# A change to a kernel

A Trainium2 kernel in raw Bass. Each change is traced through the code before it is run; then its result is given, and at the end why.

## The inputs

From the reference program:

~~~python
kernel_name = 'mk_xattn_ffn_d1_seqx_r2_0e7031'
~~~

The reference program's inputs, by name, type and shape:

~~~text
x: float32 [16, 256, 512]
ctx_1024: float32 [16, 256, 512]
L0_xattn_wq: float32 [512, 512]
L0_xattn_wk: float32 [512, 512]
L0_xattn_wv: float32 [512, 512]
L0_xattn_wo_w: float32 [512, 512]
L0_xattn_wo_b: float32 [512]
L0_ffn_W_in: float32 [512, 2048]
L0_ffn_b_in: float32 [2048]
L0_ffn_W_out: float32 [2048, 512]
L0_ffn_b_out: float32 [512]
~~~

## The kernel

This version passes the check below. Parts that the changes do not touch are left out, as marked.

~~~python
from contextlib import ExitStack
import numpy as np
import concourse.bass as bass
from concourse import mybir
ACT = mybir.ActivationFunctionType
ALU = mybir.AluOpType
AX_X = mybir.AxisListType.X
F32 = mybir.dt.float32
F32R = mybir.dt.float32r
BF16 = mybir.dt.bfloat16
F16 = mybir.dt.float16
I32 = mybir.dt.int32
ABSMAX = bass.bass_isa.ReduceOp.absmax
P = 128
NB, S, D = 16, 256, 512
H, DK = 16, 32
FF = 2048
TOK = NB * S
KC = D // P
NC4 = H // KC
WINDOW = 128
STACK = P // DK
MROW = 3 * DK
SLOTS = 8
HOT = DK + NC4 - 1
FC = FF // P
TT = 512
NT = TOK // TT
SUB = TT // P
KEPT = 2
SPILT = NT - KEPT
EPS = 1e-5
SCORE_SCALE = float(np.sqrt(DK))
CONSTS = 3
TABLES = 4
QMIN = 1e-8
MAGIC = 1.5 * 2.0 ** 23
NEG = float(np.finfo(np.float32).min)
LOADS = 8
RSQRT_SEED = float(0x5F3759DF)
LN1_OPS = 9
LN1_STATS = 5
def folded(a, axis):
    return np.concatenate(np.split(a, 2, axis)[:1] + [np.flip(np.split(a, 2, axis)[1], axis)], axis)
def constants():
# ... lines 46 to 55 left out
    hot = np.tile((np.arange(HOT) % NC4 == NC4 - 1).astype(np.float32), (P, 1))
# ... lines 57 to 62 left out
def build(nc, t):
# ... lines 64 to 66 left out
    x1_d = nc.dram_tensor("x1_scratch", [TOK, D], F32, kind="Internal").ap()
# ... lines 68 to 70 left out
    den_d = nc.dram_tensor("den_scratch", [P // NC4, NC4 * S], F32, kind="Internal").ap()
    hid_d = nc.dram_tensor("hidden_scratch", [SPILT * FC, P, TT], F32, kind="Internal").ap()
    win_rows = t["winT"].rearrange("(j p) d -> j p d", p=P)
    wout_rows = t["wout"].rearrange("(j p) d -> j p d", p=P)
    with ExitStack() as ctx:
        def sem(name):
            return ctx.enter_context(nc.semaphore(name))
        def sb(name, shape, dt=F32, where=ctx):
            return where.enter_context(nc.sbuf_tensor(name, shape, dt))
# ... lines 80 to 82 left out
        ln2_r = sb("ln2_r", [P, 2 * NB])
# ... lines 84 to 120 left out
        neg_max = sb("neg_max", [P, 2, P], F32, pa)
# ... lines 122 to 128 left out
        veps2 = roped[:, 0, 0:2 * NB]
        nt_t2 = roped[:, 1, 0:2 * NB]
# ... lines 131 to 133 left out
        pb = ExitStack()
        xq = sb("xq", [P, 2, SUB, D], F32, pb)
        wout_int = sb("wout_int", [P, FC, D], BF16, pb)
        h_kept = sb("h_kept", [P, KEPT * FC, TT], F32, pb)
# ... lines 138 to 154 left out
        pb.close()
        bank = [ctx.enter_context(nc.psum_tensor(f"bank{i}", [P, 512], F32)) for i in range(8)]
        ring = bank[0:2]
        third = [bank[i] for i in (0, 1, 6, 0, 1, 6, 0, 1, 0, 1, 2, 0, 1, 2, 0, 1)]
        before = [max([m for m in range(n) if third[m] is third[n]], default=None) for n in range(H)]
        kv_bank = bank[2:4]
        q_bank = bank[4:6]
        pv_bank = bank[6:8]
        x_bank = [bank[4], bank[6]]
        den_bank = q_bank[1]
        share = probs[:, 0:2].rearrange("p n k q -> p (n k q)")
        c_in, rope_in, ident_in, pick_in, b_out_in = (sem(n) for n in ("c_in", "rope_in", "ident_in", "pick_in", "b_out_in"))
        w_in = {n: sem("in_" + n) for n in ("wk", "wq", "wv", "wo")}
        wk_in = [w_in["wk"], sem("in_wk_second")]
        w_hi_done, w_lo_done, const_done, sel_done = sem("w_hi_done"), sem("w_lo_done"), sem("const_done"), sem("sel_done")
        ctx_in, xln_in, xres_in, win_in, x1_out = (sem(n) for n in ("ctx_in", "xln_in", "xres_in", "win_in", "x1_out"))
        ln1_chain, ln1_root, ln1_norm = sem("ln1_chain"), sem("ln1_root"), sem("ln1_norm")
        ln2_chain, y2_done, dmax_done = sem("ln2_chain"), sem("y2_done"), sem("dmax_done")
        ln2_first, ln2_end = sem("ln2_first"), sem("ln2_end")
        xt_mm, xt_hi, xt_lo = sem("xt_mm"), sem("xt_hi"), sem("xt_lo")
        ot_hi, ot_lo = sem("ot_hi"), sem("ot_lo")
        c_hi, c_lo = sem("c_hi"), sem("c_lo")
        v_mm, o_mm, v_done = sem("v_mm"), sem("o_mm"), sem("v_done")
        qk_mm = {n: sem(n + "_mm") for n in ("q", "k")}
        rope_step = {n: sem(f"rope_{n}_step") for n in ("q", "k")}
        hi_done = {n: sem(n + "_hi_done") for n in ("q", "k")}
        lo_done = {n: sem(n + "_lo_done") for n in ("q", "k")}
        stacked = {n: [sem(f"{n}_stacked{i}") for i in range(NC4)] for n in ("q", "k")}
        max_stacked = [sem(f"max_stacked{i}") for i in range(1, NC4)]
        s_mm, max_done, msplit, mT_mm, mT_done = (sem(n) for n in ("s_mm", "max_done", "msplit", "mT_mm", "mT_done"))
        st_mm, exp_done, p_ready, pv_mm = sem("st_mm"), sem("exp_done"), sem("p_ready"), sem("pv_mm")
        den_mm, den_done, den_out, share_in, share_mm, oT_out, onorm = (
            sem(n) for n in ("den_mm", "den_done", "den_out", "share_in", "share_mm", "oT_out", "onorm"))
        xres_b, res_done = sem("xres_b"), sem("res_done")
        wq_chain, wt_mm, wt_done = sem("wq_chain"), sem("wt_mm"), sem("wt_done")
        a_done = sem("a_done")
        passed, idle_done = sem("passed"), sem("idle_done")
# ... lines 192 to 206 left out
        ROPE_OPS = 6
        WQ_OPS = 7
        WO_OPS = 8
        AHEAD = 2
        LN2_OPS = 6
        FIRST_OPS = 13
        MAX_COPIES = 2
        STAGED = 16 * (STACK - 1)
        STACKS = {"k": k_st, "q": q_st}
        def steps(e, step):
            step(0, 0, False, False, True, True)
            step(1, 1, False, True, True, True)
            for b in range(2, NB - 2):
                step(b, b % 2, True, True, True, True)
            step(NB - 2, 0, True, True, True, False)
            step(NB - 1, 1, True, True, False, False)
        def wait(e, s, value):
            if isinstance(value, int) and value <= 0:
                return
            e.wait_ge(s, value)
        def chain(e, s, base, separate=False):
            n = [0]
            def link(ins):
                n[0] += 1
                ins.then_inc(s, 1)
                e.wait_ge(s, base + n[0])
                if separate:
                    apart(e)
            link.count = n
            return link
        def rsqrt_seed(dve, link, v, r):
            link(dve.tensor_scalar(r.bitcast(I32), v.bitcast(I32), 1, None, ALU.logical_shift_right))
            link(dve.tensor_scalar(r.bitcast(I32), r.bitcast(I32), -1.0, RSQRT_SEED, ALU.mult, ALU.add))
        def rsqrt(dve, link, v, r, tmp, rounds=3):
            for _ in range(rounds):
                link(dve.tensor_tensor(tmp, r, r, ALU.mult))
                link(dve.scalar_tensor_tensor(out=tmp, in0=tmp, scalar=-0.5, in1=v, op0=ALU.mult, op1=ALU.mult))
                link(dve.scalar_tensor_tensor(out=r, in0=tmp, scalar=1.5, in1=r, op0=ALU.add, op1=ALU.mult))
        def apart(e):
            e.sem_inc(passed, 1)
# ... lines 247 to 254 left out
        def _(sp):
            def load_ctx(j):
                wait(sp, c_lo, KC * j)
                sp.dma_start(ctx_raw[:], ctx_cols[:, :, bass.ds(j * S, S)]).then_inc(ctx_in, 16)
            def load_xln(j):
                wait(sp, xt_mm, 2 * j)
                sp.dma_start(x_ln[:], x_rows[bass.ds(j, 1)].rearrange("o p s d -> p (o s) d")).then_inc(xln_in, 16)
            def load_xres(j):
                wait(sp, x1_out, 16 * j)
                apart(sp)
                wait(sp, y2_done, 2 * j)
                sp.dma_start(x_res[:], x_rows[bass.ds(j, 1)].rearrange("o p s d -> p (o s) d")).then_inc(xres_in, 16)
            def store_x1(j):
                sp.wait_ge(res_done, 2 * j + 2)
                sp.dma_start(x1_rows[bass.ds(j, 1)].rearrange("o p s d -> p (o s) d"), x_res[:]).then_inc(x1_out, 16)
            def load_win(j):
                wait(sp, wq_chain, WQ_OPS * j)
                sp.dma_start(w_raw[:], win_rows[bass.ds(j, 1)].rearrange("o p d -> p (o d)")).then_inc(win_in, 16)
            def stack_group(n, j, i):
                rows = slice(DK * i, DK * (i + 1))
                if i == 0:
                    sp.wait_ge(lo_done[n], KC * (j + 1))
                    apart(sp)
                wait(sp, st_mm, H * (j - 1) + KC * (i + 1))
                for r, part in enumerate({"k": (part_hi, part_lo, part_hi), "q": (part_hi, part_hi, part_lo)}[n]):
                    sp.dma_start(STACKS[n][DK * r:DK * (r + 1), KC * i:KC * (i + 1)].bitcast(F32),
                                 part[n][rows].bitcast(F32)).then_inc(stacked[n][i], 16)
            def stack_max(b):
                sp.wait_ge(mT_done, MAX_COPIES * b + 1)
                for i in range(1, NC4):
                    sp.dma_start(q_st[MROW:P, KC * i:KC * (i + 1)].bitcast(F32),
                                 q_st[MROW:P, 0:1].bitcast(F32).to_broadcast([P - MROW, KC, S])).then_inc(max_stacked[i - 1], 16)
            def load_xq(n, par):
                wait(sp, qt_mm, n - 1)
                sp.dma_start(xq[:, par], x1_tiles[bass.ds(n, 1)].rearrange("o p u d -> p (o u) d")).then_inc(b_in_sem[par], 16)
# ... lines 290 to 308 left out
            def stack_part(n, i, r, part):
                sp.dma_start(STACKS[n][DK * r:DK * (r + 1), KC * i:KC * (i + 1)].bitcast(F32),
                             part[n][DK * i:DK * (i + 1)].bitcast(F32)).then_inc(stacked[n][i], 16)
# ... lines 312 to 367 left out
            def load_wout(j, par):
                wait(sp, wo_chain, WO_OPS * (j - 1))
                sp.dma_start(wo_raw[:, par], wout_rows[bass.ds(j, 1)].rearrange("o p d -> p (o d)")).then_inc(wo_raw_in[par], 16)
            def store_hidden(n):
                for f in range(FC):
                    sp.wait_ge(gelu_done, FC * n + f + 1)
                    sp.dma_start(hid_d[bass.ds(FC * n + f, 1)].rearrange("o p t -> p (o t)"), h_ring[:, f % 4]).then_inc(h_out[f % 4], 16)
            def tile_b(n, par, spilt, more):
                load_wout(2 * n, 0)
                load_wout(2 * n + 1, 1)
                if spilt:
                    store_hidden(n)
                if more:
                    load_xq(n + 2, par)
# ... lines 382 to 388 left out
            def load_xc(i, par, tile):
                wait(sp, qt_mm, NT)
                wait(sp, y_done, SUB * (i - 1))
                sp.dma_start(xq[:, par], x1_tiles[bass.ds(tile, 1)].rearrange("o p u d -> p (o u) d")).then_inc(xc_in[par], 16)
            def store_y(i, u, tile):
                sp.wait_ge(y_done, SUB * i + u + 1)
                sp.dma_start(out_tiles[tile, :, u], o_out[:, u % 2]).then_inc(y_out[u % 2], 16)
            def load_hidden(n, f):
                sp.dma_start(h_ring[:, f % LOADS], hid_d[FC * n + f]).then_inc(h_in[f % LOADS], 16)
            def tile_of(i):
                return SPILT + i if i < KEPT else i - KEPT
# ... lines 400 to 418 left out
            for q in y_out:
                sp.wait_ge(q, 16 * NT * SUB // 2)
        @block.tensor
        def _(pe):
            def split3(out, lhs, rhs, first, last):
                (l_hi, l_lo), (r_hi, r_lo) = lhs, rhs
                pe.matmul(out, l_hi, r_hi, start=first, stop=False)
                pe.matmul(out, l_hi, r_lo, start=False, stop=False)
                return pe.matmul(out, l_lo, r_hi, start=False, stop=last)
            def x_transposes(j, s):
                if s == 0:
                    pe.wait_ge(ln1_norm, 2 * j + 2)
                    wait(pe, wt_done, j - 1)
                    wait(pe, rope_step["q"], ROPE_OPS * j)
                elif j == 1:
                    pe.wait_ge(v_done, 1)
                else:
                    wait(pe, oT_out, 2 * j - 3)
                for c in range(KC):
                    mm = pe.transpose(x_bank[s][:, c * P:(c + 1) * P], x_ln[:, s, c * P:(c + 1) * P], ident[:])
                mm.then_inc(xt_mm, 1)
            def v_tile(j, s, chunks=range(KC)):
# ... lines 441 to 450 left out
                if chunks[-1] == KC - 1:
                    mm.then_inc(v_mm, 1)
            def qk_tile(j, which, half, cols=(0, 1)):
                src = (t_hi, t_lo) if which == "q" else (cT_hi, cT_lo)
                if cols[0] == 1:
# ... lines 456 to 499 left out
            def scores(b, n):
                if n % KC == 0:
                    for name in ("k", "q"):
                        pe.wait_ge(stacked[name][n // KC], STAGED * (b + 1))
                if n < 2:
                    wait(pe, exp_done, H * b)
                else:
                    pe.wait_ge(max_done, 2 * (H * b + n - 1))
                for qb in range(2):
                    mm = pe.matmul(ring[n % 2][:, qb * S:(qb + 1) * S], q_st[0:MROW, n, qb * P:(qb + 1) * P],
                                   k_st[0:MROW, n], start=True, stop=True)
                mm.then_inc(s_mm, 1)
            def max_transposes(b, has_proj):
                pe.wait_ge(msplit, 2 * (b + 1))
                if has_proj:
                    pe.wait_ge(v_done, 2 * (b + 2))
                else:
                    pe.wait_ge(oT_out, 2 * b)
                for qb in range(2):
                    mm = pe.transpose(pv_bank[1][:, qb * P:(qb + 1) * P], neg_max[:, qb], ident[:])
                mm.then_inc(mT_mm, 1)
            def scores_t(b, n, has_o, has_proj):
                if n in (0, 2):
                    pe.wait_ge(mT_done, MAX_COPIES * b + n // 2 + 1)
                elif n % KC == 0:
                    pe.wait_ge(max_stacked[n // KC - 1], 16 * (b + 1))
                if n < 2:
                    pe.wait_ge(max_done, 2 * H * (b + 1))
                elif n == 10 and has_o:
                    pe.wait_ge(res_done, 2 * (b - 1) + 1)
                elif n == 10:
                    pe.wait_ge(rope_step["k"], ROPE_OPS * (b + 2))
                elif n == 2 and has_proj:
                    pe.wait_ge(v_done, 2 * (b + 2) - 1)
                elif n == 2:
                    pe.wait_ge(oT_out, 2 * b - 1)
                if before[n] is not None:
                    pe.wait_ge(exp_done, H * b + before[n] + 1)
                for kb in range(2):
                    mm = pe.matmul(third[n][:, kb * S:(kb + 1) * S], k_st[:, n, kb * P:(kb + 1) * P],
                                   q_st[:, n], start=True, stop=True)
                mm.then_inc(st_mm, 1)
# ... lines 542 to 555 left out
            def denominators(b, i, kb, has_proj):
                if i == 0 and kb == 0:
                    wait(pe, den_done, b)
                    if has_proj:
                        pe.wait_ge(rope_step["q"], ROPE_OPS * (b + 2))
                one_hot = hot[:, NC4 - 1 - i:NC4 - 1 - i + DK]
                for c in range(KC):
                    n = KC * i + c
                    mm = pe.matmul(den_bank[DK * c:DK * (c + 1), 0:S], one_hot, probs[:, n % SLOTS, kb],
                                   start=i == 0 and kb == 0, stop=i == NC4 - 1 and kb == 1)
                if kb == 1:
                    mm.then_inc(den_mm, 1)
            def clump(b, par, i, has_proj):
                for kb in range(2):
                    weighted(b, par, i, kb)
                for kb in range(2):
                    denominators(b, i, kb, has_proj)
            def w_transposes(b, has_proj):
                pe.wait_ge(wq_chain, WQ_OPS * (b + 1))
                if has_proj:
                    pe.wait_ge(rope_step["q"], ROPE_OPS * (b + 2))
                else:
                    pe.wait_ge(wt_done, b)
                dst = q_bank[0][:].bitcast(BF16)
                for c in range(KC):
                    mm = pe.transpose(dst[:, c * P:(c + 1) * P], w_q[:, c * P:(c + 1) * P], ident_b[:])
                mm.then_inc(wt_mm, 1)
            def keep_busy(out, count):
                for _ in range(count):
                    pe.matmul(out[:, 0:S], idle_b[:, 0:P], idle_b, start=True, stop=True)
# ... lines 586 to 607 left out
            LAG = 2 * KC - 1
            def step(b, par, has_c, has_o, has_proj, has_xt):
                tiles = [[] for _ in range(H)]
                heavy = o_products(b - 1, has_proj) if has_o else iter(())
                def some(count):
                    for _ in range(count):
                        next(heavy, None)
                if has_proj:
                    tiles[1] += [lambda: qk_tile(b + 1, "k", 0)]
                    tiles[3] += [lambda: x_transposes(b + 1, 0), lambda: x_transposes(b + 1, 1), lambda: qk_tile(b + 1, "k", 1, (0,))]
                    tiles[5] += [lambda: qk_tile(b + 1, "k", 1, (1,)), lambda: v_tile(b + 1, 0, range(2))]
                    tiles[7] += [lambda: v_tile(b + 1, 0, range(2, KC)), lambda: qk_tile(b + 1, "q", 0, (0,))]
                    tiles[9] += [lambda: qk_tile(b + 1, "q", 0, (1,)), lambda: qk_tile(b + 1, "q", 1, (0,))]
                    tiles[11] += [lambda: qk_tile(b + 1, "q", 1, (1,))]
                    tiles[12] += [lambda: v_tile(b + 1, 1, range(1))]
                    tiles[13] += [lambda: v_tile(b + 1, 1, range(1, 2))]
                    tiles[14] += [lambda: v_tile(b + 1, 1, range(2, 3))]
                    tiles[15] += [lambda: v_tile(b + 1, 1, range(3, KC))]
                tiles[14] += [lambda: some(0)]
                for n in range(H):
                    scores(b, n)
                    for tile in tiles[n]:
                        tile()
                some(7)
                max_transposes(b, has_proj)
                some(4)
                for n, count in enumerate((1, 2, 2, 2, 1, 1, 1, 0, 1, 1, 0, 0, 1, 0, 0, 0)):
                    scores_t(b, n, has_o, has_proj)
                    some(count)
                    if n in (7, 11, 15):
                        clump(b, par, n // KC - 1, has_proj)
                assert next(heavy, "none") == "none"
                w_transposes(b, has_proj)
                clump(b, par, NC4 - 1, has_proj)
            steps(pe, step)
            def last_shares():
                pe.wait_ge(pick_in, 16)
                pe.wait_ge(exp_done, H * NB)
                for s in range(2):
                    pe.wait_ge(den_done, NB + s)
                    for i in range(NC4):
                        mm = pe.matmul(ring[s][:, i * P:(i + 1) * P], pick[:, i], den_r[:, s * P:(s + 1) * P],
                                       start=True, stop=True)
                    mm.then_inc(share_mm, 1)
            def last_products():
                j = NB - 1
                pe.wait_ge(w_lo_done, 5)
                pe.wait_ge(res_done, 2 * j)
                for s in range(2):
                    tok = slice(s * P, (s + 1) * P)
                    pe.wait_ge(ot_hi, 2 * j + s + 1)
                    for c in range(KC):
# ... lines 660 to 667 left out
            def first_tile():
                pe.wait_ge(z_done, SUB)
                pe.wait_ge(wt_done, NB)
                pe.wait_ge(oT_out, 2 * NB)
                pe.wait_ge(den_done, NB + 1)
                for u in range(SUB):
                    for c in range(KC):
                        mm = pe.transpose(bank[4 + c][:, u * P:(u + 1) * P], xq[:, 0, u, c * P:(c + 1) * P], ident[:])
                mm.then_inc(qt_mm, 1)
# ... lines 677 to 681 left out
            def q_transposes(n, par):
                for u in range(SUB):
                    pe.wait_ge(z_round, SUB * n + u + 1 - SUB)
                    if u == 0:
                        wait(pe, qt_lo, KC * n)
                        wait(pe, qt_hi, KC * n)
                    for c in range(KC):
                        mm = pe.transpose(bank[4 + c][:, u * P:(u + 1) * P], xq[:, par, u, c * P:(c + 1) * P], ident[:])
                mm.then_inc(qt_mm, 1)
            def hidden_chunk(n, par, f):
                wait(pe, gelu_done, FC * n + f - 3)
                for c in range(KC):
                    if f == 0:
                        pe.wait_ge(qt_lo, KC * n + c + 1)
                    for part in (qT_hi, qT_lo):
                        mm = pe.matmul(bank[f % 4][:], win_int[:, c, f * P:(f + 1) * P], part[:, par, c],
                                       start=c == 0 and part is qT_hi, stop=c == KC - 1 and part is qT_lo)
                mm.then_inc(h_mm, 1)
            def first_chunks():
                for c in range(KC):
                    pe.wait_ge(qt_hi, c + 1)
                    for f in range(4):
                        pe.matmul(bank[f][:], win_int[:, c, f * P:(f + 1) * P], qT_hi[:, 0, c], start=c == 0, stop=False)
                for f in range(4):
                    for c in range(KC):
                        if f == 0:
                            pe.wait_ge(qt_lo, c + 1)
                        mm = pe.matmul(bank[f][:], win_int[:, c, f * P:(f + 1) * P], qT_lo[:, 0, c], start=False, stop=c == KC - 1)
                    mm.then_inc(h_mm, 1)
            def tile_b(n, par, more, begun=0):
                for f in range(begun, FC):
                    hidden_chunk(n, par, f)
                    if f == 9 and more:
                        q_transposes(n + 1, 1 - par)
# ... lines 716 to 726 left out
            def tile_c(i, par, opening=False, closing=False):
                def product(f, u, part):
                    return pe.matmul(bank[4 * par + u][:], part[:, f % 4, u * P:(u + 1) * P], wout_int[:, f],
                                     start=f == 0 and part is g_hi, stop=f == FC - 1 and part is g_lo)
                def both(f):
                    pe.wait_ge(ghi_done, FC * i + f + 1)
                    pe.wait_ge(glo_done, FC * i + f + 1)
                wait(pe, y_done, SUB * (i - 1))
                for f in range(FC - 4 if closing else FC):
                    if opening and f == 0:
# ... lines 737 to 766 left out
        def _(act):
            def split_hi(which, j, src=roped):
                act.wait_ge(rope_step[which], ROPE_OPS * (j + 1))
                for i in range(NC4):
                    wait(act, stacked[which][i], STAGED * j)
                act.copy(part_hi[which][:], src[:]).then_inc(hi_done[which], 1)
            def ctx_hi(j):
                act.wait_ge(ctx_in, 16 * (j + 1))
                wait(act, v_mm, 2 * j)
                act.copy(cT_hi[:], ctx_raw[:]).then_inc(c_hi, 1)
            def root1(j):
                act.wait_ge(ln1_chain, LN1_OPS * j + LN1_STATS)
                act.activation(nt_t[:], veps[:], ACT.Ln).then_inc(ln1_root, 1)
                act.wait_ge(ln1_root, 2 * j + 1)
                act.activation(rstd[:], nt_t[:], ACT.Exp, scale=-0.5).then_inc(ln1_root, 1)
            def norm1(j):
                act.wait_ge(ln1_chain, LN1_OPS * (j + 1))
                for s in range(2):
                    act.activation(x_ln[:, s], x_ln[:, s], ACT.Identity, bias=nmr[:, s:s + 1],
                                   scale=rstd[:, s:s + 1]).then_inc(ln1_norm, 1)
            def lead(src, s, done):
                act.copy(t_hi[:, :, s * P:(s + 1) * P], src[s][:].rearrange("p (c t) -> p c t", c=KC)).then_inc(done, 1)
            def xt_lead(j, s):
                act.wait_ge(xt_mm, 2 * j + s + 1)
                lead(x_bank, s, xt_hi)
            def oT_copy(j, half):
                act.wait_ge(pv_mm, NC4 * j + 2 * (half + 1))
                if half == 0:
                    wait(act, ot_lo, 2 * j)
                act.copy(oT[:, 2 * half:2 * half + 2].rearrange("p i t -> p (i t)"), pv_bank[half][:]).then_inc(oT_out, 1)
            def ot_lead(j, s, has_q):
                act.wait_ge(onorm, 2 * (j + 1) if j < NB - 1 else 2 * j + s + 1)
                if s == 0 and has_q:
                    act.wait_ge(qk_mm["q"], 2 * (j + 3))
                tok = slice(s * P, (s + 1) * P)
                act.copy(t_hi[:, :, tok], oT[:, :, tok]).then_inc(ot_hi, 1)
            def v_copy(j, par, s):
                act.wait_ge(v_mm, 2 * j + s + 1)
                act.copy(v_sb[:, par, s], pv_bank[s][:].rearrange("p (h d) -> p h d", h=H)).then_inc(v_done, 1)
            def centre(j, s):
                act.wait_ge(ln2_chain, LN2_OPS * j + 3 * s + 2)
                if s == 0:
                    wait(act, dmax_done, 2 * j - 1)
                act.activation(rt[:, s].rearrange("p c t -> p (c t)"), x_res[:, s], ACT.Identity, bias=mv[:, 1, s, 0:1], scale=-1.0).then_inc(y2_done, 1)
            def max_copy(b, i, c=slice(0, KC)):
                act.wait_ge(mT_mm, b + 1)
                act.copy(q_st[MROW:P, KC * i + c.start:KC * i + c.stop, :],
                         pv_bank[1][MROW:P, 0:S].rearrange("p (o t) -> p o t", o=1).to_broadcast([P - MROW, c.stop - c.start, S])).then_inc(mT_done, 1)
            def softmax_exp(b, n):
                act.wait_ge(st_mm, H * b + n + 1)
                if n % KC == 0:
                    wait(act, den_mm, NC4 * b + n // KC - 1)
                act.activation(probs[:, n % SLOTS].rearrange("p k q -> p (k q)"), third[n][:], ACT.Exp,
                               scale=SCORE_SCALE).then_inc(exp_done, 1)
            def first_tile(u):
                act.wait_ge(b_in_sem[0], 16)
                act.wait_ge(ln2_first, FIRST_OPS)
                act.activation(xq[:, 0, u], xq[:, 0, u], ACT.Identity, bias=ln2_b[:, u:u + 1],
                               scale=ln2_r[:, u:u + 1]).then_inc(z_done, 1)
            def store_sums(j):
                act.wait_ge(den_done, j + 1)
                act.dma_start(den_d.rearrange("m (i s) -> (m i) s", s=S), den_r).then_inc(den_out, 16)
            def spread_shares(j):
                act.wait_ge(den_out, 16 * (j + 1))
                rows = den_d.rearrange("m (o e) -> m o e", o=1).to_broadcast([P // NC4, NC4, NC4 * S])
                act.dma_start(share, rows).then_inc(share_in, 16)
            def weight_hi(n):
                act.wait_ge(w_in[n], 16)
                act.copy(w_hi[n][:], weight_stage[n]).then_inc(w_hi_done, 1)
            def wk_hi(half):
                act.wait_ge(wk_in[half], 16)
                e = slice(half * S, (half + 1) * S)
                act.copy(w_hi["wk"][:, :, e], weight_stage["wk"][:, :, e]).then_inc(w_hi_done, 1)
# ... lines 840 to 858 left out
            def step(b, par, has_c, has_o, has_proj, has_xt):
# ... lines 860 to 875 left out
                if has_xt:
                    ctx_hi(b + 2)
                max_copy(b, 0, slice(0, 2))
                max_copy(b, 0, slice(2, KC))
                for n in range(H):
                    softmax_exp(b, n)
                    if n == 6 and has_proj:
                        split_hi("q", b + 1)
                    if n == 10 and has_xt:
                        root1(b + 2)
                    if n in (8, 9, 10, 11) and not has_proj:
                        first_tile(n - 8)
                oT_copy(b, 0)
                if has_o:
                    centre(b - 1, 0)
                    centre(b - 1, 1)
                oT_copy(b, 1)
                act.wait_ge(wt_mm, b + 1)
                act.copy(win_int[:, :, bass.ds(b * P, P)],
                         q_bank[0][:].bitcast(BF16)[:, 0:D].rearrange("p (c f) -> p c f", c=KC)).then_inc(wt_done, 1)
            steps(act, step)
            ot_lead(NB - 1, 0, False)
            ot_lead(NB - 1, 1, False)
            centre(NB - 1, 0)
            centre(NB - 1, 1)
            act.wait_ge(y2_done, 2 * NB)
            act.drain().then_inc(a_done, 1)
            act.wait_ge(a_done, 4)
            act.wait_ge(bset, 4)
            def scale_tile(n, par):
                act.wait_ge(b_in_sem[par], 8 * n + (16 if par == 0 else 8))
                for u in range(SUB):
                    col = bass.ds(SUB * n + u, 1)
                    act.activation(xq[:, par, u], xq[:, par, u], ACT.Identity, bias=x_b[:, col],
                                   scale=x_a[:, col]).then_inc(z_done, 1)
            def lead(n, par):
                act.wait_ge(qt_mm, n + 1)
                for c in range(KC):
                    act.copy(qT_hi[:, par, c], bank[4 + c][:]).then_inc(qt_hi, 1)
            def tile_b(n, par, spilt, more):
                for f in range(FC):
                    act.wait_ge(h_mm, FC * n + f + 1)
                    if spilt:
                        if f < 4:
                            wait(act, h_out[f], 64 * n)
                            wait(act, hmax_done, FC * n + f - 3)
                        else:
                            act.wait_ge(h_out[f % 4], 64 * n + 16 * (f // 4))
                            act.wait_ge(hmax_done, FC * n + f - 3)
                        dst = h_ring[:, f % 4]
                    else:
                        dst = h_kept[:, (n - SPILT) * FC + f]
                    act.activation(dst, bank[f % 4][:], ACT.Gelu, bias=b_in[:, f:f + 1],
                                   scale=g_scale[:, f:f + 1]).then_inc(gelu_done, 1)
                    if f == 4 and more:
                        if par == 0:
# ... lines 932 to 936 left out
            for c in range(KC):
                act.activation(qT_hi[:, 0, c], bank[4 + c][:], ACT.Identity, scale=tiny[:, 4:5]).then_inc(qt_hi, 1)
            act.activation(h_int[:, KC - 1], bank[4 + KC - 1][:], ACT.Identity, bias=magic_c[:], scale=tiny[:, 4:5]).then_inc(z_magic_act, 1)
            act.wait_ge(bset, 6)
            tile_b(0, 0, True, True)
# ... lines 942 to 948 left out
            def lead_c(i, f):
                act.wait_ge(g_done, FC * i + f + 1)
                if f >= 4:
                    act.wait_ge(y_mm, FC * i + f - 3)
                else:
                    wait(act, y_mm, FC * i + f - 3)
                act.copy(g_hi[:, f % 4], h_int[:, f % 4]).then_inc(ghi_done, 1)
            def scale_c(i, f, src, spilt):
                if spilt:
                    act.wait_ge(h_in[f % LOADS], 16 * (FC // LOADS) * src + 16 * (f // LOADS) + 16)
                wait(act, glo_done, FC * i + f - 3)
                wait(act, ghi_done, FC * i + f - 3)
                chunk = h_ring[:, f % LOADS] if spilt else h_kept[:, FC * src + f]
                act.activation(h_int[:, f % 4], chunk, ACT.Identity, bias=magic_c[:], scale=tiny[:, 5:6]).then_inc(hint_done, 1)
            def tile_c(i, src, spilt, following):
                opening = isinstance(i, int) and i == 0
                for f in range(FC):
                    if opening:
                        lead_c(i, f)
                    if f + AHEAD < FC:
                        scale_c(i, f + AHEAD, src, spilt)
                    elif following:
                        scale_c(i + 1, f + AHEAD - FC, *following)
                    if not opening:
                        lead_c(i, f)
            for f in range(AHEAD):
                scale_c(0, f, 0, False)
            for i in range(KEPT):
                tile_c(i, i, False, (i + 1, False) if i + 1 < KEPT else (0, True))
            with act.Fori(0, SPILT - 1) as i:
                tile_c(KEPT + i, i, True, (i + 1, True))
            tile_c(NT - 1, SPILT - 1, True, None)
        @block.vector
        def _(dve):
            def moments(link, src, which, s):
                link(dve.bn_stats(bn[:, which, s], src[:, s]))
                apart(dve)
                link(dve.bn_aggr(mv[:, which, s], bn[:, which, s]))
            def ln1_stats(j):
                dve.wait_ge(xln_in, 16 * (j + 1))
                link = chain(dve, ln1_chain, LN1_OPS * j)
                moments(link, x_ln, 0, 0)
                moments(link, x_ln, 0, 1)
                link(dve.tensor_scalar(veps[:], mv[:, 0, :, 1], EPS, None, ALU.add))
                assert link.count[0] == LN1_STATS
            def ln1_finish(j):
                dve.wait_ge(ln1_root, 2 * (j + 1))
                wait(dve, ln1_norm, 2 * j)
                link = chain(dve, ln1_chain, LN1_OPS * j + LN1_STATS)
                rsqrt(dve, link, veps[:], rstd[:], nt_t[:], 1)
                link(dve.scalar_tensor_tensor(out=nmr[:], in0=mv[:, 0, :, 0], scalar=-1.0, in1=rstd[:],
                                              op0=ALU.mult, op1=ALU.mult))
                assert link.count[0] == LN1_OPS - LN1_STATS
            def ln2_moments(j, s):
                dve.wait_ge(res_done, 2 * j + s + 1)
                link = chain(dve, ln2_chain, LN2_OPS * j + 3 * s)
                moments(link, x_res, 1, s)
                link(dve.tensor_copy(ln2_mv[:, bass.ds(2 * j + s, 1)], mv[:, 1, s:s + 1]))
            def largest(j, s):
                dve.wait_ge(y2_done, 2 * j + s + 1)
                dve.tensor_reduce(dmax[:, bass.ds(2 * j + s, 1)], rt[:, s].rearrange("p c t -> p (c t)"), AX_X, ALU.max,
                                  apply_absolute_value=True).then_inc(dmax_done, 1)
            def ln2_scales(link, cols):
                v, r, tmp = veps2[:, cols], ln2_r[:, cols], nt_t2[:, cols]
                link(dve.tensor_scalar(v, ln2_mv[:, cols, 1], EPS, None, ALU.add))
                rsqrt_seed(dve, link, v, r)
                yield
                rsqrt(dve, link, v, r, tmp)
                link(dve.scalar_tensor_tensor(out=ln2_b[:, cols], in0=ln2_mv[:, cols, 0], scalar=-1.0,
                                              in1=r, op0=ALU.mult, op1=ALU.mult))
            def first_tile():
                link = chain(dve, ln2_first, 0)
                for _ in ln2_scales(link, slice(0, SUB)):
                    pass
                assert link.count[0] == FIRST_OPS
            def residual(j, s):
                dve.wait_ge(o_mm, 2 * j + s + 1)
                if s == 0:
                    dve.wait_ge(xres_b, 2 * (j + 1))
                dve.tensor_tensor(x_res[:, s], kv_bank[s][:], x_res[:, s], ALU.add).then_inc(res_done, 1)
            def row_maxima(b, n):
                dve.wait_ge(s_mm, H * b + n + 1)
                apart(dve)
                for qb in range(2):
                    sc = ring[n % 2][:, qb * S:(qb + 1) * S]
                    dve.tensor_tensor_reduce(sc, sc, mask[:, (1 - qb) * P:(1 - qb) * P + S], 1.0, NEG, ALU.add, ALU.max,
                                             row_max[:, qb, n:n + 1]).then_inc(max_done, 1)
            def split_max(b):
                dve.wait_ge(max_done, 2 * H * (b + 1))
                dve.tensor_scalar(neg_max[:, :, MROW:MROW + H].bitcast(F32R), row_max[:], -1.0, None, ALU.mult).then_inc(msplit, 1)
                dve.wait_ge(msplit, 2 * b + 1)
                dve.scalar_tensor_tensor(out=neg_max[:, :, MROW + H:P].bitcast(F32R), in0=row_max[:], scalar=-1.0,
                                         in1=neg_max[:, :, MROW:MROW + H], op0=ALU.mult, op1=ALU.subtract).then_inc(msplit, 1)
            def rotate(j, which, half, dst=roped, first=False):
                base = ROPE_OPS * j + 3 * half
                a, b = (z[:].rearrange("p (c s) -> p c s", c=2) for z in (q_bank if which == "q" else kv_bank))
                cos, sin = rope[:, 0], rope[:, 1]
                s = rope_step[which]
                if half == 0:
                    dve.wait_ge(qk_mm[which], 2 * (j + 1))
                    if which == "k":
                        wait(dve, lo_done["q"], KC * j)
                        wait(dve, dmax_done, 2 * (j - 2))
                    elif not first:
                        dve.wait_ge(lo_done["k"], KC * (j + 1))
                dve.tensor_tensor(rt[:, 0], a, (cos, sin)[half], ALU.mult).then_inc(s, 1)
                dve.tensor_tensor(rt[:, 1], b, (sin, cos)[half], ALU.mult).then_inc(s, 1)
                dve.wait_ge(s, base + 2)
                dve.tensor_tensor(dst[:, 2 * half:2 * half + 2], rt[:, 0], rt[:, 1],
                                  (ALU.subtract, ALU.add)[half]).then_inc(s, 1)
                dve.wait_ge(s, base + 3)
            def rest(src, s, lead, count, done):
                dve.wait_ge(lead, count)
                tok = slice(s * P, (s + 1) * P)
                dve.tensor_tensor(t_lo[:, :, tok], src[s][:].rearrange("p (c t) -> p c t", c=KC),
                                  t_hi[:, :, tok].bitcast(F32), ALU.subtract).then_inc(done, 1)
            def xt_rest(j, s):
                rest(x_bank, s, xt_hi, 2 * j + s + 1, xt_lo)
            def invert(b):
                dve.wait_ge(den_mm, NC4 * (b + 1))
                dve.reciprocal(den_r, den_bank[:, 0:S]).then_inc(den_done, 1)
            def normalise(b, half):
                dve.wait_ge(oT_out, 2 * b + half + 1)
                dve.wait_ge(share_in, 16 * (b + 1))
                part = oT[:, 2 * half:2 * half + 2].rearrange("p i t -> p (i t)")
                dve.tensor_tensor(part, part, share[:, 2 * half * S:2 * (half + 1) * S], ALU.mult).then_inc(onorm, 1)
# ... lines 1075 to 1094 left out
            def weight_lo(i, n):
                dve.wait_ge(w_hi_done, i + 1)
                dve.tensor_tensor(w_lo[n][:], weight_stage[n], w_hi[n][:].bitcast(F32), ALU.subtract).then_inc(w_lo_done, 1)
            def ctx_rest(c):
                if c == 0:
                    dve.wait_ge(c_hi, 1)
                dve.tensor_tensor(cT_lo[:, c], ctx_raw[:, c], cT_hi[:, c].bitcast(F32), ALU.subtract).then_inc(c_lo, 1)
            def wk_rest(half):
                dve.wait_ge(w_hi_done, half + 1)
                e = slice(half * S, (half + 1) * S)
                dve.tensor_tensor(w_lo["wk"][:, :, e], weight_stage["wk"][:, :, e], w_hi["wk"][:, :, e].bitcast(F32),
                                  ALU.subtract).then_inc(w_lo_done, 1)
            def q_rest(c):
                if c == 0:
                    dve.wait_ge(hi_done["q"], 1)
                dve.tensor_tensor(part_lo["q"][:, c], roped[:, c], part_hi["q"][:, c].bitcast(F32), ALU.subtract).then_inc(lo_done["q"], 1)
# ... lines 1111 to 1115 left out
            xt_rest(0, 0)
            xt_rest(0, 1)
            dve.wait_ge(rope_in, 16)
            rotate(0, "k", 0, oT, True)
            rotate(0, "k", 1, oT, True)
            weight_lo(3, "wv")
            rotate(0, "q", 0, roped, True)
            rotate(0, "q", 1, roped, True)
            for c in range(KC):
                q_rest(c)
            dve.wait_ge(c_in, 16 * TABLES)
            ln1_stats(1)
            ln1_finish(1)
            weight_lo(4, "wo")
            def step(b, par, has_c, has_o, has_proj, has_xt):
                between = {p: [] for p in range(H // 2)}
                if has_o:
                    between[0] += [lambda: invert(b - 1)]
                    between[4] += [lambda: normalise(b - 1, 0), lambda: normalise(b - 1, 1)]
                if has_proj:
                    between[1] += [lambda: xt_rest(b + 1, 0), lambda: xt_rest(b + 1, 1)]
                    between[2] += [lambda: rotate(b + 1, "k", 0)]
                    between[3] += [lambda: rotate(b + 1, "k", 1)]
                for n in range(H):
                    row_maxima(b, n)
                    if n % 2:
                        for work in between[n // 2]:
                            work()
                split_max(b)
                if not has_proj:
                    first_tile()
                if has_proj:
                    rotate(b + 1, "q", 0)
                    rotate(b + 1, "q", 1)
                if has_o:
                    residual(b - 1, 0)
                    ln2_moments(b - 1, 0)
                if has_xt:
                    ln1_stats(b + 2)
                quantise_win(b)
                if has_xt:
                    ln1_finish(b + 2)
                if has_o:
                    residual(b - 1, 1)
                    ln2_moments(b - 1, 1)
                    largest(b - 1, 0)
                    largest(b - 1, 1)
            steps(dve, step)
            def ot_rest(j, s):
                dve.wait_ge(ot_hi, 2 * j + s + 1)
                tok = slice(s * P, (s + 1) * P)
                dve.tensor_tensor(t_lo[:, :, tok], oT[:, :, tok], t_hi[:, :, tok].bitcast(F32), ALU.subtract).then_inc(ot_lo, 1)
            dve.wait_ge(den_mm, NC4 * NB)
            for s in range(2):
                tok = slice(s * P, (s + 1) * P)
                dve.reciprocal(den_r[:, tok], den_bank[:, tok]).then_inc(den_done, 1)
            dve.wait_ge(oT_out, 2 * NB)
            for s in range(2):
                tok = slice(s * P, (s + 1) * P)
                dve.wait_ge(share_mm, s + 1)
                dve.tensor_tensor(oT[:, :, tok], oT[:, :, tok], ring[s][:].rearrange("p (i t) -> p i t", i=NC4), ALU.mult).then_inc(onorm, 1)
            ot_rest(NB - 1, 0)
            ot_rest(NB - 1, 1)
            residual(NB - 1, 0)
            ln2_moments(NB - 1, 0)
            largest(NB - 1, 0)
            residual(NB - 1, 1)
            ln2_moments(NB - 1, 1)
            link = chain(dve, ln2_end, 0)
            for _ in ln2_scales(link, slice(SUB, 2 * NB)):
                largest(NB - 1, 1)
            dve.wait_ge(dmax_done, 2 * NB)
            link(dve.tensor_tensor(ymax[:], dmax[:], ln2_r[:], ALU.mult))
            dve.drain().then_inc(a_done, 1)
            dve.wait_ge(a_done, 4)
            dve.tensor_reduce(tiny[:, 0:1], ymax[:], AX_X, ALU.max).then_inc(bset, 1)
            dve.wait_ge(bset_pool, 1)
            link = chain(dve, bset, 1)
            link(dve.tensor_scalar(tiny[:, 2:3], tiny[:, 1:2], QMIN, None, ALU.max))
            link(dve.reciprocal(tiny[:, 3:4], tiny[:, 2:3]))
            link(dve.tensor_scalar(tiny[:, 4:5], tiny[:, 3:4], 32767.0, None, ALU.mult))
            link(dve.tensor_scalar(tiny[:, 6:7], tiny[:, 2:3], 1.0 / 32767.0, 1.0 / 127.0, ALU.mult, ALU.mult))
            link(dve.tensor_scalar(g_scale[:], win_amax[:], tiny[:, 6:7], None, ALU.mult))
            for c in range(KC):
                dve.wait_ge(qt_hi, c + 1)
                if c < KC - 1:
                    dve.tensor_scalar(h_int[:, c], bank[4 + c][:], tiny[:, 4:5], MAGIC, ALU.mult, ALU.add).then_inc(z_magic, 1)
                    dve.wait_ge(z_magic, c + 1)
                else:
                    dve.wait_ge(z_magic_act, 1)
                dve.scalar_tensor_tensor(out=qT_lo[:, 0, c], in0=h_int[:, c], scalar=MAGIC, in1=qT_hi[:, 0, c],
                                         op0=ALU.subtract, op1=ALU.subtract).then_inc(qt_lo, 1)
            link(dve.tensor_scalar(x_a[:], ln2_r[:], tiny[:, 4:5], None, ALU.mult))
            link(dve.tensor_scalar(x_b[:], ln2_b[:], tiny[:, 4:5], None, ALU.mult))
            def round_tile(n, par):
                for u in range(SUB):
                    dve.wait_ge(z_done, SUB * n + u + 1)
                    dve.tensor_scalar(xq[:, par, u], xq[:, par, u], MAGIC, MAGIC, ALU.add, ALU.subtract).then_inc(z_round, 1)
            def rest(n, par):
                for c in range(KC):
                    dve.wait_ge(qt_hi, KC * n + c + 1)
                    dve.tensor_tensor(qT_lo[:, par, c], bank[4 + c][:], qT_hi[:, par, c], ALU.subtract).then_inc(qt_lo, 1)
            def quantise_wout(j, par):
                link = chain(dve, wo_chain, WO_OPS * j)
                col = bass.ds(j, 1)
                s = wp_s[:, par]
                dve.wait_ge(wo_raw_in[par], 8 * j + (16 if par == 0 else 8))
                link(dve.tensor_reduce(s[:, 0:1], wo_raw[:, par], AX_X, ALU.max, apply_absolute_value=True))
                link(dve.tensor_scalar(s[:, 1:2], s[:, 0:1], QMIN, None, ALU.max))
# ... lines 1225 to 1232 left out
            def mantissas():
                link = chain(dve, man_done, 0)
                link(dve.tensor_scalar(wout_man[:].bitcast(I32), wout_amax[:].bitcast(I32), 0x007FFFFF, 0x3F800000,
                                       ALU.bitwise_and, ALU.bitwise_or))
                link(dve.tensor_scalar(wout_man[:], wout_man[:], 0.5, None, ALU.mult))
# ... lines 1238 to 1268 left out
            def integers(i, f):
                dve.wait_ge(hint_done, FC * i + f + 1)
                dve.tensor_scalar(h_int[:, f % 4], h_int[:, f % 4], MAGIC, wout_man[:, f:f + 1],
                                  ALU.subtract, ALU.mult).then_inc(g_done, 1)
            def result(i, par, u):
                if isinstance(i, int) and i == NT - 1:
                    dve.wait_ge(y_mm, FC * (i + 1) - SUB + u + 1)
                elif u == 0:
                    dve.wait_ge(y_mm, FC * (i + 1))
                if u == 0:
                    dve.wait_ge(xc_b, SUB * (i + 1))
                if u < 2:
                    wait(dve, y_out[u], 32 * i)
# ... lines 1282 to 1285 left out
            def tile_c(i, par, has_last, has_next):
                for f in range(FC):
                    if f + 1 < FC:
                        integers(i, f + 1)
                    elif has_next:
                        integers(i + 1, 0)
                    dve.wait_ge(ghi_done, FC * i + f + 1)
                    dve.tensor_tensor(g_lo[:, f % 4], h_int[:, f % 4], g_hi[:, f % 4], ALU.subtract).then_inc(glo_done, 1)
                    if f in (2, 4, 6, 8) and has_last:
                        result(i - 1, 1 - par, f // 2 - 1)
# ... lines 1296 to 1306 left out
        def _(pool):
            def split_lo(which, j, quarter, src=roped):
                c = quarter
                if quarter == 0:
                    pool.wait_ge(hi_done[which], j + 1)
                pool.tensor_tensor(part_lo[which][:, c], src[:, c], part_hi[which][:, c].bitcast(F32), ALU.subtract).then_inc(lo_done[which], 1)
            def ctx_lo(j, quarter):
                c = quarter
                if quarter == 0:
                    pool.wait_ge(c_hi, j + 1)
                pool.tensor_tensor(cT_lo[:, c], ctx_raw[:, c], cT_hi[:, c].bitcast(F32), ALU.subtract).then_inc(c_lo, 1)
            def ot_rest(j, s):
                pool.wait_ge(ot_hi, 2 * j + s + 1)
                tok = slice(s * P, (s + 1) * P)
                pool.tensor_tensor(t_lo[:, :, tok], oT[:, :, tok], t_hi[:, :, tok].bitcast(F32), ALU.subtract).then_inc(ot_lo, 1)
            def bias_x(j):
                pool.wait_ge(xres_in, 16 * (j + 1))
                for s in range(2):
                    pool.tensor_tensor(x_res[:, s], x_res[:, s], wo_b[:], ALU.add).then_inc(xres_b, 1)
            def band(b, n):
                pool.wait_ge(exp_done, H * b + n + 1)
                apart(pool)
                far = probs[:, n % SLOTS].rearrange("p k q -> p (k q)")[:, P:3 * P].rearrange("p (o q) -> p o q", o=2)
                pool.affine_select(out=far, in_=far, compare_op=ALU.is_ge, fill=0.0, base=1 - P,
                                   pattern=[[0, 2], [1, P]], channel_multiplier=1).then_inc(p_ready, 1)
# ... lines 1332 to 1362 left out
            def bias_tile(i, par):
                pool.wait_ge(xc_in[par], 8 * i + (16 if par == 0 else 8))
                for u in range(SUB):
                    pool.wait_ge(hint_done, FC * i + 6 + 2 * u)
                    pool.tensor_tensor(xq[:, par, u], xq[:, par, u], b_out[:], ALU.add).then_inc(xc_b, 1)
# ... lines 1368 to 1370 left out
_WEIGHTS = {"wq": "L0_xattn_wq", "wk": "L0_xattn_wk", "wv": "L0_xattn_wv", "wo": "L0_xattn_wo_w"}
def kernel(**inputs):
# ... lines 1373 to 1380 left out
    arrays["wo_b"] = np.tile(a["L0_xattn_wo_b"], (P, 1))
# ... lines 1382 to 1384 left out
    arrays["b_out"] = np.tile(a["L0_ffn_b_out"], (P, 1))
# ... lines 1386 to 1388 left out
    t = {n: nc.dram_tensor("in_" + n, v.shape, mybir.dt.from_np(v.dtype), kind="ExternalInput").ap()
         for n, v in arrays.items()}
    t["out"] = nc.dram_tensor("out_0", (TOK, D), F32, kind="ExternalOutput").ap()
# ... lines 1392 to 1395 left out
~~~

## The check

Each version is built for the chip and then run in the instruction-level simulator with its race detector on. The run must end, and the outputs must be finite and agree with the reference within bounds. A version can fail by a data race, a semaphore race, a deadlock, NaN or inf, wrong values, a read of memory that it has not written, or a refusal by the build. The simulator fills memory that was never written with NaN and refuses most reads of bytes that still belong to an earlier tile.

## Change 1, to the kernel above

~~~diff
--- before.py
+++ after.py
@@ -170,7 +170,7 @@
         ctx_in, xln_in, xres_in, win_in, x1_out = (sem(n) for n in ("ctx_in", "xln_in", "xres_in", "win_in", "x1_out"))
         ln1_chain, ln1_root, ln1_norm = sem("ln1_chain"), sem("ln1_root"), sem("ln1_norm")
         ln2_chain, y2_done, dmax_done = sem("ln2_chain"), sem("y2_done"), sem("dmax_done")
-        ln2_first, ln2_end = sem("ln2_first"), sem("ln2_end")
+        ln2_first, ln2_end, ln2_root = sem("ln2_first"), sem("ln2_end"), sem("ln2_root")
         xt_mm, xt_hi, xt_lo = sem("xt_mm"), sem("xt_hi"), sem("xt_lo")
         ot_hi, ot_lo = sem("ot_hi"), sem("ot_lo")
         c_hi, c_lo = sem("c_hi"), sem("c_lo")
@@ -628,12 +628,15 @@
                     scores(b, n)
                     for tile in tiles[n]:
                         tile()
-                some(7)
+                if has_proj:
+                    some(7)
                 max_transposes(b, has_proj)
-                some(4)
-                for n, count in enumerate((1, 2, 2, 2, 1, 1, 1, 0, 1, 1, 0, 0, 1, 0, 0, 0)):
+                if has_proj:
+                    some(4)
+                counts = (1, 2, 2, 2, 1, 1, 1, 0, 1, 1, 0, 0, 1, 0, 0, 0) if has_proj else (0, 0, 0, 2, 4, 4, 4, 3, 3, 4, 0, 0, 0, 0, 0, 0)
+                for n in range(H):
                     scores_t(b, n, has_o, has_proj)
-                    some(count)
+                    some(counts[n])
                     if n in (7, 11, 15):
                         clump(b, par, n // KC - 1, has_proj)
                 assert next(heavy, "none") == "none"
@@ -898,6 +901,10 @@
             ot_lead(NB - 1, 1, False)
             centre(NB - 1, 0)
             centre(NB - 1, 1)
+            act.wait_ge(ln2_end, 1)
+            act.activation(nt_t2[:, SUB:2 * NB], veps2[:, SUB:2 * NB], ACT.Ln).then_inc(ln2_root, 1)
+            act.wait_ge(ln2_root, 1)
+            act.activation(ln2_r[:, SUB:2 * NB], nt_t2[:, SUB:2 * NB], ACT.Exp, scale=-0.5).then_inc(ln2_root, 1)
             act.wait_ge(y2_done, 2 * NB)
             act.drain().then_inc(a_done, 1)
             act.wait_ge(a_done, 4)
@@ -1008,12 +1015,17 @@
                 dve.wait_ge(y2_done, 2 * j + s + 1)
                 dve.tensor_reduce(dmax[:, bass.ds(2 * j + s, 1)], rt[:, s].rearrange("p c t -> p (c t)"), AX_X, ALU.max,
                                   apply_absolute_value=True).then_inc(dmax_done, 1)
-            def ln2_scales(link, cols):
+            def ln2_scales(link, cols, root=0):
                 v, r, tmp = veps2[:, cols], ln2_r[:, cols], nt_t2[:, cols]
                 link(dve.tensor_scalar(v, ln2_mv[:, cols, 1], EPS, None, ALU.add))
-                rsqrt_seed(dve, link, v, r)
-                yield
-                rsqrt(dve, link, v, r, tmp)
+                if root:
+                    yield
+                    dve.wait_ge(ln2_root, root)
+                    rsqrt(dve, link, v, r, tmp, 1)
+                else:
+                    rsqrt_seed(dve, link, v, r)
+                    yield
+                    rsqrt(dve, link, v, r, tmp)
                 link(dve.scalar_tensor_tensor(out=ln2_b[:, cols], in0=ln2_mv[:, cols, 0], scalar=-1.0,
                                               in1=r, op0=ALU.mult, op1=ALU.mult))
             def first_tile():
@@ -1131,7 +1143,8 @@
                 between = {p: [] for p in range(H // 2)}
                 if has_o:
                     between[0] += [lambda: invert(b - 1)]
-                    between[4] += [lambda: normalise(b - 1, 0), lambda: normalise(b - 1, 1)]
+                    if has_proj:
+                        between[4] += [lambda: normalise(b - 1, 0), lambda: normalise(b - 1, 1)]
                 if has_proj:
                     between[1] += [lambda: xt_rest(b + 1, 0), lambda: xt_rest(b + 1, 1)]
                     between[2] += [lambda: rotate(b + 1, "k", 0)]
@@ -1141,8 +1154,12 @@
                     if n % 2:
                         for work in between[n // 2]:
                             work()
+                if not has_proj:
+                    dve.wait_ge(den_out, 16 * b)
                 split_max(b)
                 if not has_proj:
+                    normalise(b - 1, 0)
+                    normalise(b - 1, 1)
                     first_tile()
                 if has_proj:
                     rotate(b + 1, "q", 0)
@@ -1182,7 +1199,7 @@
             residual(NB - 1, 1)
             ln2_moments(NB - 1, 1)
             link = chain(dve, ln2_end, 0)
-            for _ in ln2_scales(link, slice(SUB, 2 * NB)):
+            for _ in ln2_scales(link, slice(SUB, 2 * NB), 2):
                 largest(NB - 1, 1)
             dve.wait_ge(dmax_done, 2 * NB)
             link(dve.tensor_tensor(ymax[:], dmax[:], ln2_r[:], ALU.mult))
~~~

### Trace

1. Hunks in order.
   - Semaphores: adds `ln2_root`.
   - PE `step`: for `has_proj` false (only b = 15) it drops `some(7)` and `some(4)` and uses a second `counts` tuple. This moves writes to `kv_bank` (banks 2, 3).
   - ACT tail: `Ln` from `veps2[:, 4:32]` to `nt_t2`, then `Exp` to `ln2_r[:, 4:32]`.
   - DVE `ln2_scales`: a `root` branch with one Newton round.
   - DVE `step`: for b = 15 `normalise(14, 0/1)` moves behind `split_max(15)`, and a wait on `den_out` 240 goes in front of it.
   - DVE tail: passes `root=2`.

2. Semaphore use. `ln2_root` is incremented twice on ACT and nowhere else printed. ACT waits for 1 between its two increments, and DVE waits for 2. Each value has one way to be reached. The printed semaphore declarations stand below the 256 on the core, of which some are reserved, though lines 192 to 206 are not shown.

3. Number of heavy items. The old total is 7 + 4 + (1+2+2+2+1+1+1+0+1+1+0+0+1) = 24. The new tuple gives 2+4+4+4+3+3+4 = 24. The assertion `next(heavy, "none") == "none"` therefore still holds. Running totals after n = 3..9 are 2, 6, 10, 14, 17, 20, 24.

4. Do the late output products collide with `scores_t` in PSUM? `third` uses banks 0, 1, 6 for n = 0..9 and reaches bank 2 first at n = 10. The products feed `kv_bank[s]`, banks 2 and 3, as `residual` reads them. All 24 are issued by n = 9. At n = 10, `pe.wait_ge(res_done, 2 * (b - 1) + 1)` asks for 29, so DVE has finished reading bank 2. Bank 3 is not in `third`. The accumulation groups stay separate by bank. The body of `o_products` is left out, so any `keep_busy` target inside it cannot be checked.

5. Can PE wait for ever at n = 10? `res_done` 29 needs `residual(14, 0)`, which needs `o_mm` 29. If the items split evenly per half, the first 12 are issued by n = 6, and in any case all are issued by n = 9. DVE reaches `residual(14, 0)` after `split_max(15)`, two `normalise` calls and `first_tile`. None of these needs a PE instruction after `scores(15, 15)`. The wait is met.

6. Can the moved `normalise` close a cycle with ACT? ACT's `ot_lead(14, s)` waits for `onorm` 30 and lies in the unprinted lines 860 to 875. Its place can be bounded: the old PE order ran products, which need `ot_hi`, before `max_transposes`, and `max_copy` waits on `mT_mm`. Had `ot_lead(14)` stood behind `max_copy`, the passing version would have hung. ACT now stalls there until DVE finishes `split_max(15)`. DVE needs `s_mm` up to 256 before that. `scores(15, n)` waits on `stacked`, `exp_done` 240 and `max_done`, and none comes from ACT past `ot_lead`. No cycle forms.

7. Is `den_out` 240 reachable before DVE stands at it? `store_sums(14)` waits for `den_done` 15, given by `invert(14)` in `between[0]`, early in step 15. Fifteen stores at 16 each make 240. In the old order `ot_lead(14)` needed `normalise`, hence `share_in` 240, hence this store, so the store already stood before `ot_lead` on ACT. The last batch takes its shares through `share_mm`, with no printed store, so 240 is the full count and not a partial DMA count.

8. What does that wait protect? The old `normalise(14, ...)` waited for `share_in` 240 before `split_max(15)`, and `spread_shares` first waits for `den_out` 240. `split_max` therefore inherited completion of the DMA that reads `den_r`. The definition of `den_r` is left out; if it shares bytes with `neg_max`, the new wait restores exactly that order. If it does not, the wait is harmless. The spreading DMA reads DRAM and writes `share`, so it does not touch `neg_max`.

9. `share` is `probs[:, 0:2]`. Could `softmax_exp(15, 0)` overwrite slot 0 while `normalise(14, ...)` still reads it? Formerly DVE order through `msplit` covered this. Now `msplit` rises first, and PE can run `max_transposes` and `scores_t(15, 0)` at once. On ACT, however, `softmax_exp` is issued after `max_copy`, which step 6 puts behind `ot_lead(14, 0)`. That one waits for `onorm` 30, both normalisations complete. The same wait covers slot 1.

10. `oT` itself: `oT_copy(15, 0)` rewrites it after `wait(act, ot_lo, 2 * j)`, 30, and after ACT's own wait on `onorm` 30. `t_hi` is rewritten by `ot_lead(15, 0)` only after `onorm` 31. That needs `share_mm` 1, issued by PE after all of step 15, so the late products have finished reading.

11. Later ACT work in step 15. `first_tile(0)` at n = 8 needs `ln2_first` 13. DVE issues those 13 ops after `normalise` and before `residual`, with no PE dependency. Suppose the load behind `b_in_sem[0]` had to follow `res_done` 30. PE still finishes its products after `scores_t(15, 9)`, whose bank wait is `exp_done` for head 7, and ACT has done head 8 by then. This holds as well.

12. The new root, values and order. DVE's first link writes `veps2[:, 4:32]` and raises `ln2_end` to 1, after `ln2_moments(15, 1)` has filled column 31 of `ln2_mv`. ACT waits for 1, applies Ln, waits for `ln2_root` 1, then applies Exp with scale -0.5. DVE yields once, and `largest(15, 1)` needs only `y2_done` 32, from `centre(15, 1)`, issued earlier on ACT. It then waits for `ln2_root` 2 before reading `ln2_r` or overwriting `nt_t2`. Neither side needs the other's later work.

13. Earlier readers of `roped` under `nt_t2`: Pool's and ACT's splits for batch 15 precede the stacking DMAs through `lo_done`. Those precede `scores(15, 0)`, hence DVE's row maxima and `ln2_end` 1. The ACT write is ordered behind them.

14. Legality and accuracy. The operands are fp32 SBUF slices [128, 28], legal on ScalarE. EPS keeps the variance positive. The Trainium skill's page "ScalarE: Activation LUTs" names one set holding both exp and ln and warns that exp is not fp32-exact. The remaining Newton round squares a small relative error, the same recipe as `root1` plus `ln1_finish`. No printed line outside `chain` waits on a later count of `ln2_end`, and `FIRST_OPS` is untouched because `root` is 0 there.

15. Weighing. No printed line leads to a failure. The riskiest access is the late `normalise(14, ...)` read of `share` against `softmax_exp(15, 0)`. It is closed by `act.wait_ge(onorm, 2 * (j + 1) if j < NB - 1 else ...)` in `ot_lead`. What remains open is the hidden body of `o_products` and the hidden aliases. The forecast is that the version passes.

Verdict before the run: it passes the check (chance of passing: 85 in 100).

### Result

The version passed the check. It also gave the right result on a Trainium2 chip.

## Why change 1 passed

A near version failed with a data race:

~~~text
RaceCondition: Single-core race (core 0)
WRITE(neg_max) without proper synchronization with prior op READ(neg_max) that updates den_out to 240, but this WRITE only waited on den_out >= 224. The prior op is SDMA packets on HWDGE queue of Activation (qActDynamicHW) engines 0,1,2,3,4,5,6,7,8,9,10,11,12,13,14,15 (#28 on engine 0).
Prior Instruction I-11161 : ACT DMACopy wait:S[den_done]>=15 out=[dt.float32@den_scratch_set:[[256, 128], [1, 256]]] in=[dt.float32@neg_max_set:[[256, 128], [1, 256]]] queue=qActDynamicHW mode=Copy oob_is_err=True cce_op=AluOpType.bypass single_packet=False ant_dge_precooked=True  update:S[den_out]+=16
[cut]
~~~

From that version to this one:

~~~diff
--- before.py
+++ after.py
@@ -1155,4 +1155,6 @@
                         for work in between[n // 2]:
                             work()
+                if not has_proj:
+                    dve.wait_ge(den_out, 16 * b)
                 split_max(b)
                 if not has_proj:
~~~

The riskiest place is `split_max(15)`, which writes `neg_max`. `store_sums(14)` sends `den_r` to DRAM from ACT, and the message prints that DMA's source as `neg_max_set`, so the two share memory. In the kernel before the change, `normalise(14, ...)` ran in `between[4]`. Its `dve.wait_ge(share_in, 16 * (b + 1))` demanded 240. `spread_shares(14)` issues that DMA only after `act.wait_ge(den_out, 16 * (j + 1))`, also 240, so DVE knew the read was over before it wrote.

The change moves `normalise(14, ...)` behind `split_max(15)` and takes that order away. The added `dve.wait_ge(den_out, 16 * b)` restores it: with b = 15 it asks for 240, the full count of fifteen stores. The near version lacks only this wait. Its message names the write, the DMA that raises `den_out` to 240 after `den_done` 15, and a writer that had seen only 224, batch 13's store.

The deciding rule comes from the code and message, and the skill's DMA page agrees: a DMA's data is settled only at its full semaphore count, so a wait for that count, not for a lower one, orders a rewrite of the buffer it reads. The late read of `share` is held by ACT's `onorm` wait before `softmax_exp`, likely, since the call to `ot_lead` is not printed.

The trace in hindsight. The forecast was right. Step 8 decided it: it asked whether `den_r` shares bytes with `neg_max` and found that the new wait restores the lost order. The message settles the alias. Step 11 is false in "ACT has done head 8 by then": `before[9]` is 7, so `scores_t(15, 9)` guarantees only `exp_done` 248, head 7. The conclusion stands, because the products need nothing from `first_tile(0)`. Step 9 is false in "PE can run `max_transposes` and `scores_t(15, 0)` at once": `scores_t(15, 0)` first waits for `mT_done` 31, which ACT's `max_copy` gives, and by step 6 that stands behind `ot_lead(14, ...)`. Its conclusion is unharmed. Steps 6 and 9 rest on the unprinted place of `ot_lead(14, ...)`, inferred from the old PE order, and steps 4 and 5 on the unprinted body of `o_products`; the pass agrees with all four.

To carry over. When an operation is moved later on its engine, list what its waits also protected for the instructions it used to precede, above all a DMA still reading a buffer that one of them rewrites under another name. Check that a replacement wait asks for that DMA's full count.
